# Second-layer attention, table path without row maxima: part of the bias addition moved to the PE through a split float32r bias, with the on-chip buffers resized to fit

A Trainium2 kernel in raw Bass, reviewed for correctness before it was run.

## The reference

~~~python
import numpy as np
import jax
import jax.numpy as jnp
def _softmax(x, axis=-1):
    return jax.nn.softmax(x, axis=axis)
def _gelu(x):
    return jax.nn.gelu(x, approximate=True)
def _silu(x):
    return jax.nn.silu(x)
def _sigmoid(x):
    return jax.nn.sigmoid(x)
def _layernorm(x, axis=-1, eps=1e-05):
    m = jnp.mean(x, axis=axis, keepdims=True)
    v = jnp.var(x, axis=axis, keepdims=True)
    return (x - m) / jnp.sqrt(v + eps)
def _scatter_add(tgt, idx, src, axis=0):
    return tgt.at[idx].add(src)
def _segment_sum(src, seg, n):
    return jax.ops.segment_sum(src, seg, n)
kernel_name = 'mk_seq_preln_d2_jaxref_r4_d2b7ec'
def setup_inputs(seed: int=0):
    np.random.seed(seed)
    _w = jnp.asarray
    def _L0_attn_setup():
        import jax, jax.numpy as jnp
        import numpy as np
        D_MODEL = 256
        NUM_HEADS = 16
        HEAD_DIM = D_MODEL // NUM_HEADS
        BATCH = 4
        SEQ = 512
        def circulant(x, c, b):
            d = c.shape[0]
            y = jnp.fft.irfft(jnp.fft.rfft(x, axis=-1) * jnp.fft.rfft(c), n=d, axis=-1)
            return y + b
        key = jax.random.key(seed)
        ks = jax.random.split(key, 9)
        scale = 1.0 / np.sqrt(D_MODEL)
        inp = {'x': jax.random.normal(ks[0], (BATCH, SEQ, D_MODEL), dtype=jnp.float32), 'wq_c': jax.random.normal(ks[1], (D_MODEL,), dtype=jnp.float32) * scale, 'wq_b': jnp.zeros((D_MODEL,), dtype=jnp.float32), 'wk_c': jax.random.normal(ks[2], (D_MODEL,), dtype=jnp.float32) * scale, 'wk_b': jnp.zeros((D_MODEL,), dtype=jnp.float32), 'wv_c': jax.random.normal(ks[3], (D_MODEL,), dtype=jnp.float32) * scale, 'wv_b': jnp.zeros((D_MODEL,), dtype=jnp.float32), 'wo_c': jax.random.normal(ks[4], (D_MODEL,), dtype=jnp.float32) * scale, 'wo_b': jnp.zeros((D_MODEL,), dtype=jnp.float32)}
        return inp
    _L0_attn_in = _L0_attn_setup()
    def _L0_ffn_setup():
        import jax, jax.numpy as jnp
        import numpy as np
        EPS = 0.05
        N_ITERS = 20
        TOP_K = 2
        def _sinkhorn(cost, n_iters=N_ITERS, epsilon=EPS):
            la = cost / epsilon
            for _ in range(n_iters):
                la = la - jax.scipy.special.logsumexp(la, axis=-1, keepdims=True)
                la = la - jax.scipy.special.logsumexp(la, axis=-2, keepdims=True)
            return jnp.exp(la)
        key = jax.random.key(seed)
        k0, k1, k2, k3, k4 = jax.random.split(key, 5)
        B, T, D, F, E = (2, 512, 256, 1024, 8)
        x = jax.random.normal(k0, (B, T, D), dtype=jnp.float32)
        gate_W = jax.random.normal(k1, (E, D), dtype=jnp.float32) * 0.02
        W_gate = jax.random.normal(k2, (E, F, D), dtype=jnp.float32) * 0.02
        W_up = jax.random.normal(k3, (E, F, D), dtype=jnp.float32) * 0.02
        W_down = jax.random.normal(k4, (E, D, F), dtype=jnp.float32) * 0.02
        return {'x': x, 'gate_W': gate_W, 'W_gate': W_gate, 'W_up': W_up, 'W_down': W_down}
    _L0_ffn_in = _L0_ffn_setup()
    def _L1_attn_setup():
        import jax, jax.numpy as jnp
        import numpy as np
        B, S, D = (2, 512, 256)
        H = 16
        K = 21
        HD = D // H
        def _tisa_bias(amplitudes, sharpness, offsets, seq_len):
            rel = jnp.arange(-(seq_len - 1), seq_len, dtype=jnp.float32)
            d = rel[None, None, :] - offsets[:, :, None]
            scores = amplitudes[:, :, None] * jnp.exp(-jnp.abs(sharpness)[:, :, None] * d * d)
            scores = scores.sum(axis=1)
            idx = jnp.arange(seq_len)
            rel_idx = idx[None, :] - idx[:, None] + (seq_len - 1)
            return scores[:, rel_idx]
        key = jax.random.key(seed)
        ks = jax.random.split(key, 7)
        x = jax.random.normal(ks[0], (B, S, D), dtype=jnp.float32)
        w_in = jax.random.normal(ks[1], (D, 3 * D), dtype=jnp.float32) * (1.0 / np.sqrt(D))
        w_gate = jax.random.normal(ks[2], (D, 2 * D), dtype=jnp.float32) * (1.0 / np.sqrt(D))
        b_gate = jnp.zeros((2 * D,), dtype=jnp.float32)
        amplitudes = jax.random.normal(ks[3], (H, K), dtype=jnp.float32) * 0.1
        sharpness = jax.random.uniform(ks[4], (H, K), dtype=jnp.float32, minval=0.05, maxval=0.3)
        max_fv, min_fv = (S // 2, 5)
        offsets = jax.random.uniform(ks[5], (H, K), dtype=jnp.float32, minval=-float(max_fv), maxval=float(max_fv))
        return {'x': x, 'w_in': w_in, 'w_gate': w_gate, 'b_gate': b_gate, 'amplitudes': amplitudes, 'sharpness': sharpness, 'offsets': offsets}
    _L1_attn_in = _L1_attn_setup()
    def _L1_ffn_setup():
        import jax, jax.numpy as jnp
        import numpy as np
        FP8_MAX = 448.0
        key = jax.random.key(seed)
        k_x, k_w, k_b = jax.random.split(key, 3)
        B, S, IN, OUT = (4, 2048, 256, 256)
        x = jax.random.normal(k_x, (B, S, IN), dtype=jnp.float32)
        w_fp32 = jax.random.normal(k_w, (OUT, IN), dtype=jnp.float32)
        weight_fp8 = w_fp32.astype(jnp.float8_e4m3fn).astype(jnp.float32)
        bias = jax.random.normal(k_b, (OUT,), dtype=jnp.float32)
        input_scale = jnp.ones((1,), dtype=jnp.float32)
        weight_scale = jnp.ones((1,), dtype=jnp.float32)
        return {'x': x, 'weight_fp8': weight_fp8, 'bias': bias, 'input_scale': input_scale, 'weight_scale': weight_scale}
    _L1_ffn_in = _L1_ffn_setup()
    _d = {'L0_attn_x': _L0_attn_in['x'], 'L0_attn_wq_c': _L0_attn_in['wq_c'], 'L0_attn_wq_b': _L0_attn_in['wq_b'], 'L0_attn_wk_c': _L0_attn_in['wk_c'], 'L0_attn_wk_b': _L0_attn_in['wk_b'], 'L0_attn_wv_c': _L0_attn_in['wv_c'], 'L0_attn_wv_b': _L0_attn_in['wv_b'], 'L0_attn_wo_c': _L0_attn_in['wo_c'], 'L0_attn_wo_b': _L0_attn_in['wo_b'], 'L0_ffn_gate_W': _L0_ffn_in['gate_W'], 'L0_ffn_W_gate': _L0_ffn_in['W_gate'], 'L0_ffn_W_up': _L0_ffn_in['W_up'], 'L0_ffn_W_down': _L0_ffn_in['W_down'], 'L1_attn_w_in': _L1_attn_in['w_in'], 'L1_attn_w_gate': _L1_attn_in['w_gate'], 'L1_attn_b_gate': _L1_attn_in['b_gate'], 'L1_attn_amplitudes': _L1_attn_in['amplitudes'], 'L1_attn_sharpness': _L1_attn_in['sharpness'], 'L1_attn_offsets': _L1_attn_in['offsets'], 'L1_ffn_weight_fp8': _L1_ffn_in['weight_fp8'], 'L1_ffn_bias': _L1_ffn_in['bias'], 'L1_ffn_input_scale': _L1_ffn_in['input_scale'], 'L1_ffn_weight_scale': _L1_ffn_in['weight_scale']}
    _x0 = _d['L0_attn_x']
    _d['L0_attn_x'] = jax.random.normal(jax.random.fold_in(jax.random.key(seed), 1), (4, 1024, 256), dtype=_x0.dtype)
    del _x0
    return _d
def reference(L0_attn_x, L0_attn_wq_c, L0_attn_wq_b, L0_attn_wk_c, L0_attn_wk_b, L0_attn_wv_c, L0_attn_wv_b, L0_attn_wo_c, L0_attn_wo_b, L0_ffn_gate_W, L0_ffn_W_gate, L0_ffn_W_up, L0_ffn_W_down, L1_attn_w_in, L1_attn_w_gate, L1_attn_b_gate, L1_attn_amplitudes, L1_attn_sharpness, L1_attn_offsets, L1_ffn_weight_fp8, L1_ffn_bias, L1_ffn_input_scale, L1_ffn_weight_scale):
    def _L0_attn_ref(x, wq_c, wq_b, wk_c, wk_b, wv_c, wv_b, wo_c, wo_b):
        import jax, jax.numpy as jnp
        import numpy as np
        D_MODEL = 256
        NUM_HEADS = 16
        HEAD_DIM = D_MODEL // NUM_HEADS
        BATCH = 4
        SEQ = 512
        def circulant(x, c, b):
            d = c.shape[0]
            y = jnp.fft.irfft(jnp.fft.rfft(x, axis=-1) * jnp.fft.rfft(c), n=d, axis=-1)
            return y + b
        bs, seq_len, dm = x.shape
        Q = circulant(x, wq_c, wq_b)
        K = circulant(x, wk_c, wk_b)
        V = circulant(x, wv_c, wv_b)
        Q = Q.reshape(bs, seq_len, NUM_HEADS, HEAD_DIM)
        K = K.reshape(bs, seq_len, NUM_HEADS, HEAD_DIM)
        V = V.reshape(bs, seq_len, NUM_HEADS, HEAD_DIM)
        scale = HEAD_DIM ** (-0.5)
        attn_logits = jnp.einsum('bqhd,bkhd->bhqk', Q, K) * scale
        attn_weights = jax.nn.softmax(attn_logits, axis=-1)
        out_heads = jnp.einsum('bhqk,bkhd->bqhd', attn_weights, V)
        out_merge = out_heads.reshape(bs, seq_len, dm)
        out = circulant(out_merge, wo_c, wo_b)
        return out
    def _L0_ffn_ref(x, gate_W, W_gate, W_up, W_down):
        import jax, jax.numpy as jnp
        import numpy as np
        EPS = 0.05
        N_ITERS = 20
        TOP_K = 2
        def _sinkhorn(cost, n_iters=N_ITERS, epsilon=EPS):
            la = cost / epsilon
            for _ in range(n_iters):
                la = la - jax.scipy.special.logsumexp(la, axis=-1, keepdims=True)
                la = la - jax.scipy.special.logsumexp(la, axis=-2, keepdims=True)
            return jnp.exp(la)
        B, T, D = x.shape
        xf = x.reshape(B * T, D)
        logits = xf @ gate_W.T
        pi = _sinkhorn(-logits)
        _, top_idx = jax.lax.top_k(pi, TOP_K)
        g = jnp.einsum('nd,efd->enf', xf, W_gate)
        u = jnp.einsum('nd,efd->enf', xf, W_up)
        y = jnp.einsum('enf,edf->end', jax.nn.silu(g) * u, W_down)
        n_ar = jnp.arange(xf.shape[0])
        out = jnp.zeros_like(xf)
        for k in range(TOP_K):
            out = out + y[top_idx[:, k], n_ar] * pi[:, k:k + 1]
        return out.reshape(B, T, D)
    def _L1_attn_ref(x, w_in, w_gate, b_gate, amplitudes, sharpness, offsets):
        import jax, jax.numpy as jnp
        import numpy as np
        B, S, D = (2, 512, 256)
        H = 16
        K = 21
        HD = D // H
        def _tisa_bias(amplitudes, sharpness, offsets, seq_len):
            rel = jnp.arange(-(seq_len - 1), seq_len, dtype=jnp.float32)
            d = rel[None, None, :] - offsets[:, :, None]
            scores = amplitudes[:, :, None] * jnp.exp(-jnp.abs(sharpness)[:, :, None] * d * d)
            scores = scores.sum(axis=1)
            idx = jnp.arange(seq_len)
            rel_idx = idx[None, :] - idx[:, None] + (seq_len - 1)
            return scores[:, rel_idx]
        b, s, d = x.shape
        proj = x @ w_in
        k, v, q = jnp.split(proj, 3, axis=-1)
        def heads(t):
            return t.reshape(b, s, H, HD).transpose(0, 2, 1, 3)
        q, k, v = (heads(q), heads(k), heads(v))
        scale = 1.0 / jnp.sqrt(jnp.float32(HD))
        scores = jnp.einsum('bhqd,bhkd->bhqk', q, k) * scale
        scores = scores + _tisa_bias(amplitudes, sharpness, offsets, s)[None]
        weights = jax.nn.softmax(scores, axis=-1)
        attn = jnp.einsum('bhqk,bhkd->bhqd', weights, v)
        out = attn.transpose(0, 2, 1, 3).reshape(b, s, d)
        gated = out @ w_gate + b_gate
        a, g = jnp.split(gated, 2, axis=-1)
        return a * jax.nn.sigmoid(g)
    def _L1_ffn_ref(x, weight_fp8, bias, input_scale, weight_scale):
        import jax, jax.numpy as jnp
        import numpy as np
        FP8_MAX = 448.0
        x_q = jnp.clip(x / input_scale, -FP8_MAX, FP8_MAX)
        x_dq = x_q.astype(jnp.float8_e4m3fn).astype(x.dtype) * input_scale
        w_dq = weight_fp8 * weight_scale
        out = jnp.einsum('bsi,oi->bso', x_dq, w_dq) + bias
        return out
    x = L0_attn_x
    x = x + _L0_attn_ref(_layernorm(x, axis=-1), L0_attn_wq_c, L0_attn_wq_b, L0_attn_wk_c, L0_attn_wk_b, L0_attn_wv_c, L0_attn_wv_b, L0_attn_wo_c, L0_attn_wo_b)
    x = x + _L0_ffn_ref(_layernorm(x, axis=-1), L0_ffn_gate_W, L0_ffn_W_gate, L0_ffn_W_up, L0_ffn_W_down)
    x = x + _L1_attn_ref(_layernorm(x, axis=-1), L1_attn_w_in, L1_attn_w_gate, L1_attn_b_gate, L1_attn_amplitudes, L1_attn_sharpness, L1_attn_offsets)
    x = x + _L1_ffn_ref(_layernorm(x, axis=-1), L1_ffn_weight_fp8, L1_ffn_bias, L1_ffn_input_scale, L1_ffn_weight_scale)
    return x
_drawn_inputs = setup_inputs
def setup_inputs(seed=0):
    import zlib
    import numpy as np
    out = dict(_drawn_inputs(seed))
    spreads = {'L0_attn_wq_b': (0.0, 0.397),
     'L0_attn_wk_b': (0.0, 2.0),
     'L0_attn_wv_b': (0.0, 0.1),
     'L0_attn_wo_b': (0.0, 0.1),
     'L1_attn_b_gate': (0.0, 0.1)}
    factors = {'L0_ffn_gate_W': 8.0,
     'L0_ffn_W_gate': 8.0,
     'L0_ffn_W_up': 8.0,
     'L0_ffn_W_down': 8.0,
     'L1_attn_amplitudes': 64.0,
     'L1_attn_sharpness': 64.0,
     'L1_attn_offsets': 57.49}
    for name, (base, spread) in spreads.items():
        noise = np.random.default_rng([zlib.crc32(name.encode()), seed]).standard_normal(out[name].shape)
        drawn = base * np.exp(spread * noise) if base else spread * noise
        out[name] = jnp.asarray(drawn.astype(out[name].dtype))
    for name, factor in factors.items():
        out[name] = (out[name] * factor).astype(out[name].dtype)
    return out
~~~

## The kernel before

This version passed the check below.

Parts that the change does not touch are left out, as marked.

~~~python
import numpy as np
from contextlib import ExitStack
import concourse.bass as bass
from concourse import mybir
FP32 = mybir.dt.float32
BF16 = mybir.dt.bfloat16
FP32R = mybir.dt.float32r
I32 = mybir.dt.int32
ALU = mybir.AluOpType
ACT = mybir.ActivationFunctionType
AX = mybir.AxisListType
P = 128
B, S, D = 4, 1024, 256
N = B * S
NT = N // P
BT = S // P
DC = D // P
H, HD = 16, 16
GH = 4
NG = H // GH
VW = HD + 1
EXPERTS, F = 8, 1024
FC = F // P
LN_EPS = 1e-5
SINKHORN_EPS, SINKHORN_ITERS = 0.05, 20
MOE_TILES = 2 * NT + EXPERTS - 1
SCORE_SCALE = HD ** -0.5
HALF = 512
Q_SLOTS = (0, 0, 0, 1, 1, 2)
K_SLOTS = (0, 1, 2, 0, 1, 0)
QK_ROWS = len(Q_SLOTS) * HD
MAX_PARTS = 3
FAST_RANGE = 60.0
TINY = 1.1754944e-38
class Done:
    def __init__(self, sem, step):
        self.sem, self.step, self.needed, self.value = sem, step, False, None
class Sem:
    def __init__(self, handle):
# ... lines 40 to 44 left out
    def number(self):
        count = 0
        for done in self.marks:
            if done.needed or done.step > 1:
                count += done.step
                done.value = count
class Queues:
    ENGINES = ("tensor", "vector", "scalar", "gpsimd", "sync")
    def __init__(self, nc, ctx, name="main"):
        self.nc, self.ctx, self.name = nc, ctx, name
        self.steps = {e: [] for e in self.ENGINES}
        self.done = {e: Sem(ctx.enter_context(nc.semaphore(f"{name}_{e}_done"))) for e in self.ENGINES}
        self.lanes = {}
        self.branches = []
    def _queue(self, engine, emit, after, done):
        waits = []
        for a in after:
            if a is not None:
                a.needed = True
                waits.append(a)
        self.steps[engine].append((emit, waits, done))
        return done
    def pe(self, emit, *after):
        return self._queue("tensor", emit, after, self.done["tensor"].mark())
    def dve(self, emit, *after):
# ... lines 70 to 74 left out
    def lane(self, name):
        if name not in self.lanes:
            self.lanes[name] = Sem(self.ctx.enter_context(self.nc.semaphore(f"{self.name}_{name}")))
# ... lines 78 to 105 left out
    def play(self, eng, name):
        waited = {}
        for emit, waits, done in self.steps[name]:
            for w in waits:
                if waited.get(w.sem, 0) < w.value:
                    eng.wait_ge(w.sem.handle, w.value)
                    waited[w.sem] = w.value
            if emit is not None:
                instruction = emit(eng)
                if done is not None and (done.needed or done.step > 1):
                    instruction.then_inc(done.sem.handle, done.step)
    def emit(self):
# ... lines 118 to 124 left out
LN_EXP = "natural_log_exp_and_others"
class Ring:
    def __init__(self, n):
        self.n, self.at, self.readers = n, 0, [()] * n
# ... lines 129 to 134 left out
class Arena:
    def __init__(self, nc):
        self.nc, self.stack = nc, ExitStack()
    def __call__(self, name, shape, dtype=FP32):
        return self.stack.enter_context(self.nc.sbuf_tensor(name, shape, dtype))
# ... lines 140 to 143 left out
def make_constants(m):
    q, sb = m.q, m.keep
    m.ident = sb("ident", [P, P])
    m.ident16 = sb("ident16", [P, P], BF16)
    m.ones = sb("ones", [P, P])
    m.head_ones = sb("head_ones", [P, P // HD], BF16)
    m.ones16 = sb("ones16", [P, P // HD], BF16)
    m.before = sb("before", [P, P])
    z = q.pool(lambda e: e.memset(m.ident[:, :], 0.0))
    z16 = q.pool(lambda e: e.memset(m.ident16[:, :], 0.0))
    o = q.pool(lambda e: e.memset(m.ones[:, :], 1.0))
    o16 = q.pool(lambda e: e.memset(m.ones16[:, :], 1.0))
    i1 = q.pool(lambda e: e.affine_select(out=m.ident[:, :], in_=m.ident[:, :], compare_op=ALU.not_equal,
                                          fill=1.0, base=0, pattern=[[-1, P]], channel_multiplier=1), z)
    i2 = q.pool(lambda e: e.affine_select(out=m.ident16[:, :], in_=m.ident16[:, :],
# ... lines 159 to 169 left out
def across(row, parts):
    return bass.AP(tensor=row.tensor, offset=row.offset, ap=[[0, parts], *[list(x) for x in row.ap]])
def layernorm(m, w, x, xn, *ready, factor=None):
    q = m.q
    stats, mv, v, y, t = w["stats"], w["mv"], w["v"], w["y"], w["t"]
    marks = [q.dve(lambda e, i=i: e.bn_stats(stats[:, i, :], x[:, i, :]), *ready) for i in range(BT)]
    marks = [q.dve(lambda e, i=i: e.bn_aggr(mv[:, i, :], stats[:, i, :]), marks[i]) for i in range(BT)]
    v1 = q.dve(lambda e: e.tensor_scalar(v[:, :], mv[:, :, 1], LN_EPS, None, ALU.add), marks[-1])
    l = q.act(lambda e: e.activation(y[:, :], v[:, :], ACT.Ln), v1)
    l = q.act(lambda e: e.activation(y[:, :], y[:, :], ACT.Exp, scale=-0.5), l)
    a = q.dve(lambda e: e.tensor_tensor(t[:, :], y[:, :], y[:, :], ALU.mult), l)
    a = q.dve(lambda e: e.tensor_tensor(t[:, :], t[:, :], v[:, :], ALU.mult), a)
    a = q.dve(lambda e: e.tensor_scalar(t[:, :], t[:, :], -0.5, 1.5, ALU.mult, ALU.add), a)
    a = q.dve(lambda e: e.tensor_tensor(y[:, :], y[:, :], t[:, :], ALU.mult), a)
    if factor is not None:
        a = q.dve(lambda e: e.tensor_scalar(y[:, :], y[:, :], factor, None, ALU.mult), a)
    for i in range(BT):
        last = q.dve(lambda e, i=i: e.tensor_scalar(xn[:, i, :], x[:, i, :], mv[:, i, 0:1], y[:, i:i + 1],
                                                    ALU.subtract, ALU.mult), a)
    return last
def layernorm_scratch(sb, name):
    return {"stats": sb(name + "stats", [P, BT, 6]), "mv": sb(name + "mv", [P, BT, 2]),
            "v": sb(name + "v", [P, BT]), "y": sb(name + "y", [P, BT]), "t": sb(name + "t", [P, BT])}
def transpose_batch(m, ring, src, dst, ready, dst_free=()):
    q = m.q
    out = []
    for c in range(DC):
        slot, free = ring.take()
        ps = m.psum[:, slot * S:(slot + 1) * S]
        for t in range(BT):
            tr = q.pe(lambda e, t=t, c=c, ps=ps: e.transpose(ps[:, t * P:(t + 1) * P],
                                                             src[:, t, c * P:(c + 1) * P], m.ident[:, :]),
                      ready, m.constants, *free)
        cp = q.act(lambda e, c=c, ps=ps: e.activation(dst[:, c, :], ps, ACT.Copy), tr, *dst_free)
        ring.free(slot, cp)
        out.append(cp)
    return out
def project(m, layer, open_batch, weights, biases, parts):
    q, nc = m.q, m.nc
    sb = Arena(nc)
    n = f"L{layer}_"
    w = [sb(n + f"w{i}", [P, DC, D]) for i in range(3)]
    b_qk = sb(n + "b_qk", [P, 2, DC])
    b_v = sb(n + "b_v", [P, D])
    x = sb(n + "x", [P, 2, BT, D])
    xn = sb(n + "xn", [P, 2, BT, D])
    xT = sb(n + "xT", [P, 2, DC, S])
    split = [sb(n + f"part{i}", [P, 2, S], BF16) for i in range(3)]
    rest = sb(n + "rest", [P, 2, S])
    square = sb(n + "square", [P, 2, S], BF16)
    lnw = layernorm_scratch(sb, n)
    nmax = m.norms
    got_w = [q.dma(n + "w_in", w[i][:, :, :], weights[i].rearrange("(c p) n -> p c n", p=P), queue="scalar")
             for i in range(3)][-1]
    if biases is None:
        zb = q.dve(lambda e: e.memset(b_qk[:, :, :], 0.0))
        zv = q.dve(lambda e: e.memset(b_v[:, :], 0.0))
        bias_ready = (zb, zv)
    else:
        for i in range(2):
            last = q.dma(n + "b_in", b_qk[:, i, :], biases[i], queue="scalar")
        last = q.dma(n + "b_in", b_v[:, :], across(biases[2], P), queue="scalar")
        bias_ready = (last,)
    ones_in = q.pool(lambda e: e.memset(m.v[:, :, :], 1.0))
    ring = Ring(4)
    x_ring, xT_ring, part_ring, rest_ring, square_ring = Ring(2), Ring(2), Ring(2), Ring(2), Ring(2)
    def fetch(b):
        xs, free = x_ring.take()
        return xs, open_batch(b, xs, x[:, xs, :, :], free)
    def normalise(fetched):
        xs, combine = fetched
        got, kept = combine()
        return xs, kept, layernorm(m, lnw, x[:, xs, :, :], xn[:, xs, :, :], got)
    def turn(xs, kept, normed):
# ... lines 244 to 250 left out
    for b in range(B):
# ... lines 252 to 254 left out
        for op in range(2):
            for c in range(DC):
                slot, free = ring.take()
                ps = m.psum[:, slot * S:(slot + 1) * S]
                for j in range(S // HALF):
                    for k in range(DC):
                        mm = q.pe(lambda e, op=op, c=c, j=j, k=k, ps=ps, ts=ts: e.matmul(
                            ps[:, j * HALF:(j + 1) * HALF], w[op][:, k, c * P:(c + 1) * P],
                            xT[:, ts, k, j * HALF:(j + 1) * HALF], start=(k == 0), stop=(k == DC - 1)),
                            got_w, *made, *free)
                bias = b_qk[:, op, c:c + 1]
                s, s_free = part_ring.take()
                hi = q.act(lambda e, s=s, ps=ps, bias=bias: e.activation(split[0][:, s, :], ps, ACT.Identity,
                                                                         bias=bias), mm, *bias_ready, *s_free)
                z, z_free = square_ring.take()
                sq = q.act(lambda e, z=z, s=s: e.activation(square[:, z, :], split[0][:, s, :], ACT.Square),
                           hi, *z_free)
                r, r_free = rest_ring.take()
                rs = q.dve(lambda e, s=s, r=r, ps=ps, bias=bias: e.scalar_tensor_tensor(
                    out=rest[:, r, :], in0=ps, scalar=bias, in1=split[0][:, s, :], op0=ALU.add,
                    op1=ALU.subtract), hi, *r_free)
                ring.free(slot, rs)
                mid = q.act(lambda e, s=s, r=r: e.activation(split[1][:, s, :], rest[:, r, :], ACT.Copy), rs)
                low = q.pool(lambda e, s=s, r=r: e.tensor_tensor(split[2][:, s, :], rest[:, r, :],
                                                                 split[1][:, s, :], ALU.subtract), mid, *s_free)
                rest_ring.free(r, low)
                sent = [q.dma(n + f"part_out{s}", parts[op, i, b, c * P:(c + 1) * P, :], split[i][:, s, :], done)
                        for i, done in enumerate((hi, mid, low))][-1]
                part_ring.free(s, sent, sq)
                def norms(op=op, c=c, b=b, z=z, sq=sq):
                    nslot, n_free = ring.take()
                    nps = m.psum[0:P // HD, nslot * S:(nslot + 1) * S]
                    for j in range(S // HALF):
                        nm = q.pe(lambda e, j=j: e.matmul(
                            nps[:, j * HALF:(j + 1) * HALF], m.head_ones[:, :],
                            square[:, z, j * HALF:(j + 1) * HALF], start=True, stop=True), sq, *n_free)
                    square_ring.free(z, nm)
                    mx = q.dve(lambda e: e.reduce_max(nmax[:, op, c * B + b:c * B + b + 1], nps, AX.X), nm)
# ... lines 293 to 300 left out
        for half in range(2):
            slot, free = ring.take()
            ps = m.psum[:, slot * S:(slot + 1) * S]
            for i in range(BT // 2):
                t = half * (BT // 2) + i
                for k in range(DC):
                    mm = q.pe(lambda e, i=i, t=t, k=k, ps=ps, ts=ts: e.matmul(
                        ps[:, i * D:(i + 1) * D], xT[:, ts, k, t * P:(t + 1) * P], w[2][:, k, :],
                        start=(k == 0), stop=(k == DC - 1)), *free)
# ... lines 310 to 321 left out
def load_tokens(m, x_dram):
    src = x_dram.rearrange("(b t p) d -> b p t d", p=P, t=BT)
    def open_batch(b, slot, x, free):
        got = m.q.dma(f"x_in{slot}", x, src[b, :, :, :], *free)
        return lambda: (got, ())
    return open_batch
def score_bound(m, layer, table_range):
    q = m.q
    s = m.bound
    a = q.dve(lambda e: e.tensor_tensor(s[0:H // DC, 0:DC * B], m.norms[:, 0, :], m.norms[:, 1, :], ALU.mult))
    a = q.dve(lambda e: e.reduce_max(s[0:H // DC, 8:9], s[0:H // DC, 0:DC * B], AX.X), a)
    t = q.pe(lambda e: e.transpose(m.psum[0:1, 0:H // DC], s[0:H // DC, 8:9],
                                   m.ident[0:H // DC, 0:H // DC]), a)
    a = q.dve(lambda e: e.reduce_max(s[0:1, 9:10], m.psum[0:1, 0:H // DC], AX.X), t)
    a = q.dve(lambda e: e.tensor_scalar(s[0:1, 9:10], s[0:1, 9:10], 1e-12, 1e15, ALU.max, ALU.min), a)
    a = q.act(lambda e: e.activation(s[0:1, 9:10], s[0:1, 9:10], ACT.Ln), a)
    a = q.act(lambda e: e.activation(s[0:1, 10:11], s[0:1, 9:10], ACT.Exp, scale=0.5), a)
    a = q.dve(lambda e: e.tensor_scalar(s[0:1, 10:11], s[0:1, 10:11], 1.01 * SCORE_SCALE, None, ALU.mult), a)
    if table_range is not None:
        hi = q.dve(lambda e: e.tensor_tensor(s[0:1, 11:12], s[0:1, 10:11], table_range[:, 0:1], ALU.add), a)
        lo = q.dve(lambda e: e.tensor_tensor(s[0:1, 12:13], s[0:1, 10:11], table_range[:, 1:2], ALU.add), a)
    else:
        hi = q.dve(lambda e: e.tensor_copy(s[0:1, 11:12], s[0:1, 10:11]), a)
        lo = q.dve(lambda e: e.tensor_copy(s[0:1, 12:13], s[0:1, 10:11]), a)
    a = q.dve(lambda e: e.tensor_tensor(s[0:1, 13:14], s[0:1, 11:12], s[0:1, 12:13], ALU.add), hi, lo)
    flag = q.dve(lambda e: e.tensor_scalar(m.flag[0:1, 0:1], s[0:1, 13:14], FAST_RANGE, None, ALU.is_le), a)
    b = q.pe(lambda e: e.matmul(m.psum[:, HALF:HALF + 1], m.ones[0:1, :], s[0:1, 11:12], start=True, stop=True), a)
    c = q.dve(lambda e: e.tensor_scalar(m.shift[:, 0:1], m.psum[:, HALF:HALF + 1], -1.0, None, ALU.mult), b)
    return flag, c
def attention(m, layer, parts, tables, om, order, row_max):
    q, nc = m.q, m.nc
    sb = Arena(nc)
    n = f"A{layer}{'r' if row_max else 'f'}_"
    rows = QK_ROWS + MAX_PARTS if row_max else QK_ROWS
    qa = sb(n + "qa", [P, 2, GH, S], BF16)
    ka = sb(n + "ka", [P, 2, GH, S], BF16)
    n_probs = 8
    probs = sb(n + "probs", [P, n_probs, S])
    o_sb = sb(n + "o_sb", [P, 2, S])
    rec = sb(n + "rec", [P, 2, BT, GH])
    TW = 2 * S - P
    if tables is not None:
        bias = sb(n + "bias", [P, 1 if row_max else 2, GH, TW])
        if row_max:
            mirrored = sb(n + "mirrored", [P, 1, GH, TW])
    s_ring, p_ring, qk_ring, o_ring, t_ring = Ring(3), Ring(n_probs), Ring(2), Ring(2), Ring(1 if row_max else 2)
    O = m.psum[:, 3 * S:4 * S]
    o_free = ()
    src = parts.rearrange("o i b (h d) t -> o i b d h t", d=HD)
    q.load_tables(LN_EXP)
    if row_max:
        nm = sb(n + "nm", [P, GH * BT])
        rm = sb(n + "rm", [GH * BT, P])
        rmp = sb(n + "rmp", [GH * BT, MAX_PARTS, P], BF16)
        one = q.pool(lambda e: e.memset(ka[QK_ROWS:P, :, :, :], 1.0))
    def load(g, b):
        s, free = qk_ring.take()
        for op, slots, dst in ((0, Q_SLOTS, qa), (1, K_SLOTS, ka)):
            for r, part in enumerate(slots):
                got = q.dma(n + f"qk_in{s}", dst[r * HD:(r + 1) * HD, s, :, :],
                            src[op, part, b, :, g * GH:(g + 1) * GH, :], *free)
        return s, got
    def load_table(g):
        s, free = t_ring.take()
        for i in range(GH):
            for which, dst in enumerate((bias, mirrored) if row_max else (bias,)):
                row = tables[which, g * GH + i, :]
                got = q.dma(n + f"bias_in{s}", dst[:, s, i, :],
                            bass.AP(tensor=row.tensor, offset=row.offset, ap=[[1, P], [1, TW]]), *free)
        return s, got
    todo = []
    def finish(g, b, os_, moved):
        slot, free = s_ring.take()
        ps = m.psum[:, slot * S:(slot + 1) * S]
        for t in range(BT):
            tr = q.pe(lambda e, t=t, os_=os_, ps=ps: e.transpose(
                ps[:, t * P:(t + 1) * P], o_sb[:, os_, t * P:(t + 1) * P], m.ident[:, :]), moved, *free)
        v = ps.rearrange("p (t i c) -> p t i c", i=GH, c=P // GH)
        rc = q.dve(lambda e, v=v, os_=os_: e.reciprocal(rec[:, os_, :, :], v[:, :, :, HD]), tr)
        r = rec[:, os_, :, :]
        r = bass.AP(tensor=r.tensor, offset=r.offset, ap=[*[list(a) for a in r.ap], [0, HD]])
        nr = q.dve(lambda e, v=v, r=r, g=g, b=b: e.tensor_tensor(
            om[:, b * BT:(b + 1) * BT, g * GH * HD:(g + 1) * GH * HD].rearrange("p t (i d) -> p t i d", d=HD),
            v[:, :, :, 0:HD], r, ALU.mult), rc)
        s_ring.free(slot, nr)
        o_ring.free(os_, nr)
    def find_row_max(b, s, got, t_slot, t_got):
        for i in range(GH):
            for t in range(BT):
                slot, free = s_ring.take()
                ps = m.psum[:, slot * S:(slot + 1) * S]
                for j in range(S // HALF):
                    mm = q.pe(lambda e, i=i, t=t, j=j, ps=ps: e.matmul(
                        ps[:, j * HALF:(j + 1) * HALF], qa[0:QK_ROWS, s, i, t * P:(t + 1) * P],
                        ka[0:QK_ROWS, s, i, j * HALF:(j + 1) * HALF], start=True, stop=True), got, *free)
                if tables is not None:
                    row = mirrored[:, t_slot, i, P * t:P * t + S][:, ::-1]
                    mm = q.dve(lambda e, ps=ps, row=row: e.scalar_tensor_tensor(
                        out=ps, in0=ps, scalar=SCORE_SCALE, in1=row, op0=ALU.mult, op1=ALU.add), mm, t_got)
                mx = q.dve(lambda e, i=i, t=t, ps=ps: e.tensor_reduce(
                    out=nm[:, i * BT + t:i * BT + t + 1], in_=ps, axis=AX.X, op=ALU.max, negate=True), mm)
                s_ring.free(slot, mx)
        if tables is not None:
            mx = q.dve(lambda e: e.tensor_scalar(nm[:, :], nm[:, :], 1.0 / SCORE_SCALE, None, ALU.mult), mx)
        slot, free = s_ring.take()
        ps = m.psum[:, slot * S:(slot + 1) * S]
        tr = q.pe(lambda e: e.transpose(ps[0:GH * BT, 0:P], nm[:, :], m.ident[:, :]), mx, *free)
        a = q.dve(lambda e: e.tensor_copy(rmp[:, 0, :], ps[0:GH * BT, 0:P]), tr)
        a = q.dve(lambda e: e.tensor_tensor(rm[:, :], ps[0:GH * BT, 0:P], rmp[:, 0, :], ALU.subtract), a)
        s_ring.free(slot, a)
        a = q.dve(lambda e: e.tensor_copy(rmp[:, 1, :], rm[:, :]), a)
        a = q.dve(lambda e: e.tensor_tensor(rmp[:, 2, :], rm[:, :], rmp[:, 1, :], ALU.subtract), a)
        for i in range(MAX_PARTS):
            row = QK_ROWS + i
            got = q.dma(n + "max_in", qa[row:row + 1, s, :, :].rearrange("a h t -> a (h t)"),
                        rmp[:, i, :], a)
        q.dve(lambda e: e.memset(rm[:, 0:1], 0.0), got)
# ... lines 439 to 441 left out
    table_of, tables_at = {}, {}
    if tables is not None:
        table_of[groups[0][0]] = load_table(groups[0][0])
    quads = []
    state = {}
    def queue_pv(j):
        nonlocal o_free
        g, b, kt, slots, exps = quads[0]
        for i in range(GH):
            h = g * GH + i
            pv = q.pe(lambda e, i=i, j=j, h=h, kt=kt, b=b, sl=slots[i]: e.matmul(
                O[32 * i:32 * (i + 1), j * HALF:(j + 1) * HALF],
                m.v[:, b * BT + kt, h * VW:h * VW + 32], probs[:, sl, j * HALF:(j + 1) * HALF],
                start=(kt == 0), stop=(kt == BT - 1)), *exps, *(o_free if kt == 0 else ()))
        if j == 0:
            return
        quads.pop(0)
        for sl in slots:
            p_ring.free(sl, pv)
        if kt == BT - 1:
            os_, free = o_ring.take()
            if tables is None:
                moved = q.dve(lambda e, os_=os_: e.tensor_copy(o_sb[:, os_, :], O), pv, *free)
            else:
                moved = q.act(lambda e, os_=os_: e.activation(o_sb[:, os_, :], O, ACT.Copy), pv, *free)
            o_free = (moved,)
            todo.append([g, b, os_, moved])
    def drain():
        while quads:
            for j in range(S // HALF):
                queue_pv(j)
        while todo:
            finish(*todo.pop(0))
    for at, (g, b) in enumerate(groups):
        s, got = loads.pop(at)
        ready = (got,)
        t_slot = None
        if tables is not None:
            if g not in table_of:
                table_of[g] = load_table(g)
            t_slot, t_got = table_of[g]
        if row_max:
            drain()
            ready = (got, find_row_max(b, s, got, t_slot, t_got if tables is not None else None), one)
        for kt in range(BT):
            slots, exps = [], []
            for i in range(GH):
                slot, free = s_ring.take()
                ps = m.psum[:, slot * S:(slot + 1) * S]
                for j in range(S // HALF):
                    mm = q.pe(lambda e, i=i, j=j, kt=kt, s=s, ps=ps: e.matmul(
                        ps[:, j * HALF:(j + 1) * HALF], ka[0:rows, s, i, kt * P:(kt + 1) * P],
                        qa[0:rows, s, i, j * HALF:(j + 1) * HALF], start=True, stop=True), *ready, *free)
                sl, p_free = p_ring.take()
                shift = {} if row_max else {"bias": m.shift[:, 0:1]}
                if tables is None:
                    ex = q.act(lambda e, sl=sl, ps=ps, shift=shift: e.activation(
                        probs[:, sl, :], ps, ACT.Exp, scale=SCORE_SCALE, **shift), mm, *p_free)
                    s_ring.free(slot, ex)
                else:
                    row = bias[:, t_slot, i, P * kt:P * kt + S][:, ::-1]
                    biased = q.dve(lambda e, sl=sl, ps=ps, row=row: e.scalar_tensor_tensor(
                        out=probs[:, sl, :], in0=ps, scalar=SCORE_SCALE, in1=row, op0=ALU.mult, op1=ALU.add),
                        mm, t_got, *p_free)
                    s_ring.free(slot, biased)
                    ex = q.act(lambda e, sl=sl, shift=shift: e.activation(
                        probs[:, sl, :], probs[:, sl, :], ACT.Exp, **shift), biased)
                slots.append(sl)
                exps.append(ex)
                if i >= 2 and quads:
                    queue_pv(i - 2)
                if i == 3 and kt == 2 and todo:
                    finish(*todo.pop(0))
            quads.append((g, b, kt, slots, exps))
            if kt == 0 and at + 1 < len(groups):
                loads[at + 1] = load(*groups[at + 1])
                g1 = groups[at + 1][0]
                if tables is not None and not row_max and g1 not in table_of:
                    table_of[g1] = load_table(g1)
        qk_ring.free(s, mm)
        if tables is not None and not any(x[0] == g for x in groups[at + 1:]):
            t_ring.free(t_slot, biased)
    drain()
    q.barrier()
    sb.close()
def widen(ap, n):
    return bass.AP(tensor=ap.tensor, offset=ap.offset, ap=[*[list(a) for a in ap.ap], [0, n]])
def repeat(ap, n):
    a = [list(x) for x in ap.ap]
    return bass.AP(tensor=ap.tensor, offset=ap.offset, ap=[a[0], [0, n], *a[1:]])
def close_first_attention(m, om, x_dram, wo_dram, bo_dram, gate_dram, x1_dram, rows_dram, la):
    q = m.q
# ... lines 534 to 545 left out
    got_w = q.dma("close_w", gate[:, :, :], gate_dram.rearrange("(c p) n -> p c n", p=P))
    ring = Ring(4)
    x_ring, x1_ring, omT_ring, xnT_ring = Ring(3), Ring(3), Ring(2), Ring(2)
    x_src = x_dram.rearrange("(b t p) d -> b p t d", p=P, t=BT)
    x1_dst = x1_dram.rearrange("(b t p) d -> b p t d", p=P, t=BT)
    def open_batch(b):
# ... lines 552 to 558 left out
        for half in range(2):
            slot, free = ring.take()
            ps = m.psum[:, slot * S:(slot + 1) * S]
            for i in range(BT // 2):
                t = half * (BT // 2) + i
                for k in range(DC):
                    mm = q.pe(lambda e, i=i, t=t, k=k, ps=ps, o=o: e.matmul(
                        ps[:, i * D:(i + 1) * D], omT[:, o, k, t * P:(t + 1) * P], wo[:, k, :],
                        start=(k == 0), stop=(k == DC - 1)), *made, got_w, *free)
# ... lines 568 to 579 left out
    def route_batch(b, normed):
# ... lines 581 to 584 left out
        for t in range(BT):
            for k in range(DC):
                mm = q.pe(lambda e, t=t, k=k, ps=ps, o=o: e.matmul(
                    ps[:, t * EXPERTS:(t + 1) * EXPERTS], xnT[:, o, k, t * P:(t + 1) * P], gate[:, k, :],
                    start=(k == 0), stop=(k == DC - 1)), *made, *free)
# ... lines 590 to 601 left out
def sinkhorn(m, la, pi, beside):
# ... lines 603 to 605 left out
    E = EXPERTS
# ... lines 607 to 619 left out
    for _ in range(SINKHORN_ITERS):
        next(beside, None)
        a = q.dve(lambda e: e.reduce_max(mx[:, :], la[:, :, :], AX.X), a)
        a = q.dve(lambda e: e.tensor_tensor(la[:, :, :], la[:, :, :], widen(mx[:, :], E), ALU.subtract), a)
        a = q.act(lambda e: e.activation(ex[:, :, :], la[:, :, :], ACT.Exp), a)
        a = q.dve(lambda e: e.reduce_sum(sm[:, :], ex[:, :, :], AX.X), a)
        a = q.act(lambda e: e.activation(sm[:, :], sm[:, :], ACT.Ln), a)
        a = q.dve(lambda e: e.tensor_tensor(la[:, :, :], la[:, :, :], widen(sm[:, :], E), ALU.subtract), a)
        a = q.dve(lambda e: e.reduce_max(cm[:, :], by_expert, AX.X), a)
        a = q.pe(lambda e: e.transpose(ps_t, cm[:, :], m.ident[:, :]), a)
        a = q.dve(lambda e: e.reduce_max(gm[:, :], ps_t, AX.X), a)
        a = q.dve(lambda e: e.tensor_scalar(dg[:, :], m.ident[0:E, 0:E], gm[:, 0:1], None, ALU.mult), a)
        a = q.pe(lambda e: e.matmul(ps_m, m.ones[0:E, :], dg[:, :], start=True, stop=True), a)
        a = q.dve(lambda e: e.tensor_tensor(la[:, :, :], la[:, :, :], repeat(ps_m, NT), ALU.subtract), a)
        a = q.act(lambda e: e.activation(ex[:, :, :], la[:, :, :], ACT.Exp), a)
        a = q.dve(lambda e: e.reduce_sum(cs[:, :], ex[:, :, :].rearrange("p t e -> p e t"), AX.X), a)
        a = q.pe(lambda e: e.matmul(ps_s, m.ones[:, :], cs[:, :], start=True, stop=True), a)
        a = q.act(lambda e: e.activation(cl[:, :], ps_s, ACT.Ln), a)
        a = q.dve(lambda e: e.tensor_tensor(la[:, :, :], la[:, :, :], repeat(cl[:, :], NT), ALU.subtract), a)
    for _ in beside:
        pass
# ... lines 641 to 643 left out
W_BUFS = 2
AHEAD = W_BUFS + 1
def route(m, pi, slots, tokens, plan):
    q = m.q
    sb = Arena(m.nc)
    E = EXPERTS
# ... lines 650 to 670 left out
    J = MOE_TILES
# ... lines 672 to 683 left out
    r0 = q.pool(lambda e: e.iota(rank[:, :], pattern=[[-1, E]], base=E, channel_multiplier=0,
                                 allow_small_or_imprecise_dtypes=True))
    j0 = q.pool(lambda e: e.iota(j_iota[:, :], pattern=[[1, J]], base=0, channel_multiplier=0,
                                 allow_small_or_imprecise_dtypes=True))
    c0 = q.pool(lambda e: e.iota(count_up[:, :], pattern=[[1, P]], base=0, channel_multiplier=0,
                                 allow_small_or_imprecise_dtypes=True))
    j0 = q.pool(lambda e: e.iota(name[:, :], pattern=[[1, NT]], base=0, channel_multiplier=NT,
                                 allow_small_or_imprecise_dtypes=True), j0, c0)
    a = q.dve(lambda e: e.tensor_scalar(eq[:, :, :], pi[:, :, :], TINY, None, ALU.is_ge), r0, j0)
    a = q.dve(lambda e: e.tensor_tensor(key[:, :, :], pi[:, :, :], eq[:, :, :], ALU.mult), a)
# ... lines 694 to 704 left out
    flat = both[:, :, :].rearrange("p t e -> p (t e)")
    p1 = q.pe(lambda e: e.matmul(m.psum[:, 0:NT * E], m.before[:, :], flat, start=True, stop=True), a)
    p2 = q.pe(lambda e: e.matmul(m.psum[:, HALF:HALF + NT * E], m.ones[:, :], flat, start=True, stop=True), a)
    a = q.dve(lambda e: e.tensor_copy(pos[:, :, :].rearrange("p t e -> p (t e)"), m.psum[:, 0:NT * E]), p1)
    a = q.dve(lambda e: e.tensor_copy(total[:, :, :].rearrange("p t e -> p (t e)"),
# ... lines 710 to 718 left out
    a = q.dve(lambda e, cur=cur: e.tensor_tensor(pos[:, :, :], pos[:, :, :], cur[:, :, :], ALU.add), a)
    a = q.dve(lambda e: e.tensor_tensor(pos[:, :, :], pos[:, :, :], total[:, :, :], ALU.subtract), a)
    a = q.dve(lambda e, count=count: e.tensor_scalar(tiles_i[:, :], count, float(P - 1), None, ALU.add), a)
    a = q.dve(lambda e: e.tensor_scalar(tiles_i[:, :], tiles_i[:, :], P.bit_length() - 1, None,
# ... lines 723 to 728 left out
    for k in range(AHEAD):
        of = follower[:, k - 1, :] if k else seat[:, :]
        a = q.dve(lambda e, of=of: e.tensor_tensor(later[:, :, :], repeat(seat[:, :], E), widen(of, E), ALU.is_gt), a)
        a = q.dve(lambda e: e.tensor_tensor(later[:, :, :], later[:, :, :], repeat(score[:, :], E), ALU.mult), a)
# ... lines 733 to 742 left out
    end = cur
    a = q.dve(lambda e, end=end: e.tensor_tensor(tiles[:, :], end[:, :], tiles[:, :], ALU.subtract), a)
    a = q.dve(lambda e: e.scalar_tensor_tensor(out=pos[:, :, :], in0=repeat(tiles[:, :], NT), scalar=float(P),
                                               in1=pos[:, :, :], op0=ALU.mult, op1=ALU.add), a)
# ... lines 747 to 754 left out
    h = q.dve(lambda e: e.tensor_copy(place[:, :, :], place_i[:, :, :]), h)
    hot_ring = Ring(n_hot)
    T = m.psum[:, 2 * HALF:2 * HALF + MOE_TILES]
    for i in range(2 * NT):
# ... lines 759 to 761 left out
        t_hot = q.dve(lambda e, s=s, i=i: e.tensor_scalar(tile_hot[:, s, :], count_up[:, 0:MOE_TILES],
                                                          place[:, 0, i:i + 1], name[:, i % NT:i % NT + 1],
                                                          ALU.is_equal, ALU.mult), h)
        mm = q.pe(lambda e, s=s, i=i: e.matmul(T, row_hot[:, s, :], tile_hot[:, s, :], start=(i == 0),
                                               stop=(i == 2 * NT - 1)), r_hot, t_hot)
        hot_ring.free(s, mm)
# ... lines 768 to 795 left out
EXPERT, SECOND, THIRD, FOURTH, IS_NEW, BUFFER, OTHER_BUFFER = range(7)
ROW_BUFS = 6
def experts(m, tokens, plan, weights, rows_dram, queue_y):
    q = m.q
    sb = Arena(m.nc)
    WIDE = 2 * DC * F + FC * D
    DOWN_AT = 2 * DC * F
# ... lines 803 to 811 left out
    J = MOE_TILES
    GU = m.psum[:, 0:2 * F].rearrange("p (a f) -> p a f", a=2)
    HT = m.psum[:, 2 * F:3 * F]
    XT = m.psum[:, 3 * F:3 * F + DC * P]
    Y = m.psum[:, 3 * F + HALF:3 * F + HALF + D]
    x_ring, xT_ring, y_ring = Ring(ROW_BUFS), Ring(2), Ring(2)
    buffer_of = {}
    def planned(eng, row, j):
        return eng.value_load(plan[0:1, row, j:j + 1], min_val=0, max_val=(1 if row == IS_NEW else
                                                                           W_BUFS - 1 if row >= BUFFER else
                                                                           EXPERTS - 1))
    def fetch_first(row, buf, a, b, lane, *after):
# ... lines 824 to 826 left out
    def fetch(j, cond, after):
        def emit(e):
            only_if = {"cond": planned(e, IS_NEW, j) > 0} if cond else {}
            return e.dma_start(w_raw[:, bass.ds(planned(e, OTHER_BUFFER, j), 1), :],
                               weights[bass.ds(planned(e, FOURTH, j), 1), :, :].rearrange("e p n -> p e n"),
                               **only_if)
        return q.dma_by("sync", "weights_in", emit, after)
    def high_part(j, a, b, got, *free, flag=None, is_set=1):
        got.needed = True
        def emit(e):
            buf = bass.ds(planned(e, OTHER_BUFFER, j), 1)
# ... lines 838 to 873 left out
    def wait_for_weights(j):
# ... lines 875 to 887 left out
        q.steps["tensor"].append((emit, [], None))
    def product(j, out, left, at, n, start, stop, ready, free):
        for i, (part, w) in enumerate(((0, w_high), (0, w_low), (1, w_high))):
            def emit(e, part=part, w=w, i=i):
                moving = w[:, bass.ds(buffer(e, j), 1), at:at + n].rearrange("p a n -> p (a n)")
                return e.matmul(out, left[part].bitcast(FP32R), moving.bitcast(FP32R),
                                start=start and i == 0, stop=stop and i == 2)
            mm = q.pe(emit, *ready, *free)
        return mm
    def up_product(j, which, o, ready, free):
        for half in range(F // HALF):
            for c in range(DC):
# ... lines 900 to 903 left out
    def turn_hidden(done):
# ... lines 905 to 913 left out
        return l
    def down(j, ready):
        nonlocal Y_free, hT_free
        for f in range(FC):
# ... lines 918 to 1001 left out
def bias_tables(m, sb, amplitudes, sharpness, offsets, tables_dram, table_range):
# ... lines 1003 to 1005 left out
    R = H * terms // groups
    W = 2 * S
# ... lines 1008 to 1042 left out
    L = W - 1
# ... lines 1044 to 1162 left out
def build_program(nc, ctx, t, out_dram):
# ... lines 1164 to 1166 left out
    m.psum = ctx.enter_context(nc.psum_tensor("psum", [P, 8 * HALF], FP32))[:, :]
    def scratch(name, shape, dtype=FP32):
        return nc.dram_tensor(name, shape, dtype, kind="Internal").ap()
# ... lines 1170 to 1181 left out
    slots = m.keep("slots", [P, 2, NT], I32)
    def attend(layer, om, tables, order):
        main = m.q
        paths = []
# ... lines 1186 to 1226 left out
def kernel(**inputs):
# ... lines 1228 to 1261 left out
    for name, value in laid.items():
        value = np.ascontiguousarray(value)
        arrays[f"in_{name}"] = value
        tensors[name] = nc.dram_tensor(f"in_{name}", value.shape, mybir.dt.from_np(value.dtype),
                                       kind="ExternalInput").ap()
    out = nc.dram_tensor("out_x", [N, D], FP32, kind="ExternalOutput").ap()
# ... lines 1268 to 1272 left out
~~~

## The change

In the fast path of the biased attention, the vector engine adds the bias table to every score tile. This version takes that work off it for head 0 of each group at key tiles 5, 6 and 7. The bias is prescaled by `1.0 / SCORE_SCALE`, split into two float32r parts, and accumulated onto the QK product in PSUM by two identity matmuls, so the scalar engine can exponentiate straight from PSUM. SBUF for the parts and a float32r identity comes from cutting `probs` to seven slots and `o_sb`/`rec` to one.

~~~diff
--- before.py
+++ after.py
@@ -203,8 +203,10 @@
         cp = q.act(lambda e, c=c, ps=ps: e.activation(dst[:, c, :], ps, ACT.Copy), tr, *dst_free)
         ring.free(slot, cp)
         out.append(cp)
     return out
+PE_BIASED = (5, 6, 7)
+PARTS_FROM = P * PE_BIASED[0]
 def project(m, layer, open_batch, weights, biases, parts):
     q, nc = m.q, m.nc
     sb = Arena(nc)
     n = f"L{layer}_"
@@ -354,18 +356,22 @@
     n = f"A{layer}{'r' if row_max else 'f'}_"
     rows = QK_ROWS + MAX_PARTS if row_max else QK_ROWS
     qa = sb(n + "qa", [P, 2, GH, S], BF16)
     ka = sb(n + "ka", [P, 2, GH, S], BF16)
-    n_probs = 8
+    n_probs, n_out = (8, 2) if tables is None or row_max else (7, 1)
     probs = sb(n + "probs", [P, n_probs, S])
-    o_sb = sb(n + "o_sb", [P, 2, S])
-    rec = sb(n + "rec", [P, 2, BT, GH])
+    o_sb = sb(n + "o_sb", [P, n_out, S])
+    rec = sb(n + "rec", [P, n_out, BT, GH])
     TW = 2 * S - P
     if tables is not None:
         bias = sb(n + "bias", [P, 1 if row_max else 2, GH, TW])
         if row_max:
             mirrored = sb(n + "mirrored", [P, 1, GH, TW])
-    s_ring, p_ring, qk_ring, o_ring, t_ring = Ring(3), Ring(n_probs), Ring(2), Ring(2), Ring(1 if row_max else 2)
+        else:
+            bias_parts = sb(n + "bias_parts", [P, 2, TW - PARTS_FROM])
+            ident_r = sb(n + "ident_r", [P, P])
+            ident_ready = q.dve(lambda e: e.tensor_copy(ident_r[:, :].bitcast(FP32R), m.ident[:, :]))
+    s_ring, p_ring, qk_ring, o_ring, t_ring = Ring(3), Ring(n_probs), Ring(2), Ring(n_out), Ring(1 if row_max else 2)
     O = m.psum[:, 3 * S:4 * S]
     o_free = ()
     src = parts.rearrange("o i b (h d) t -> o i b d h t", d=HD)
     q.load_tables(LN_EXP)
@@ -388,8 +394,16 @@
                 row = tables[which, g * GH + i, :]
                 got = q.dma(n + f"bias_in{s}", dst[:, s, i, :],
                             bass.AP(tensor=row.tensor, offset=row.offset, ap=[[1, P], [1, TW]]), *free)
         return s, got
+    def split_bias(t_slot, got, free):
+        b0 = bias[:, t_slot, 0, PARTS_FROM:TW]
+        h = q.dve(lambda e: e.tensor_scalar(bias_parts[:, 0, :].bitcast(FP32R), b0, 1.0 / SCORE_SCALE, None,
+                                            ALU.mult), got, *free)
+        return q.dve(lambda e: e.scalar_tensor_tensor(
+            out=bias_parts[:, 1, :].bitcast(FP32R), in0=b0, scalar=1.0 / SCORE_SCALE, in1=bias_parts[:, 0, :],
+            op0=ALU.mult, op1=ALU.subtract), h)
+    parts_of, parts_free = None, ()
     todo = []
     def finish(g, b, os_, moved):
         slot, free = s_ring.take()
         ps = m.psum[:, slot * S:(slot + 1) * S]
@@ -479,23 +493,34 @@
         if tables is not None:
             if g not in table_of:
                 table_of[g] = load_table(g)
             t_slot, t_got = table_of[g]
+            if not row_max and parts_of != g:
+                parts_of, parts_got = g, split_bias(t_slot, t_got, parts_free)
         if row_max:
             drain()
             ready = (got, find_row_max(b, s, got, t_slot, t_got if tables is not None else None), one)
         for kt in range(BT):
             slots, exps = [], []
             for i in range(GH):
                 slot, free = s_ring.take()
                 ps = m.psum[:, slot * S:(slot + 1) * S]
+                by_pe = tables is not None and not row_max and i == 0 and kt in PE_BIASED
                 for j in range(S // HALF):
-                    mm = q.pe(lambda e, i=i, j=j, kt=kt, s=s, ps=ps: e.matmul(
+                    mm = q.pe(lambda e, i=i, j=j, kt=kt, s=s, ps=ps, by_pe=by_pe: e.matmul(
                         ps[:, j * HALF:(j + 1) * HALF], ka[0:rows, s, i, kt * P:(kt + 1) * P],
-                        qa[0:rows, s, i, j * HALF:(j + 1) * HALF], start=True, stop=True), *ready, *free)
+                        qa[0:rows, s, i, j * HALF:(j + 1) * HALF], start=True, stop=not by_pe), *ready, *free)
+                    for part in range(2 if by_pe else 0):
+                        to = P * kt + S - j * HALF - PARTS_FROM
+                        mm = q.pe(lambda e, j=j, ps=ps, part=part, to=to: e.matmul(
+                            ps[:, j * HALF:(j + 1) * HALF], ident_r[:, :].bitcast(FP32R),
+                            bias_parts[:, part, to - HALF:to][:, ::-1].bitcast(FP32R), start=False,
+                            stop=(part == 1)), parts_got, ident_ready)
+                if by_pe:
+                    parts_free = (mm,)
                 sl, p_free = p_ring.take()
                 shift = {} if row_max else {"bias": m.shift[:, 0:1]}
-                if tables is None:
+                if tables is None or by_pe:
                     ex = q.act(lambda e, sl=sl, ps=ps, shift=shift: e.activation(
                         probs[:, sl, :], ps, ACT.Exp, scale=SCORE_SCALE, **shift), mm, *p_free)
                     s_ring.free(slot, ex)
                 else:
~~~

## The check

The check is the build for the chip, then a run in the instruction-level simulator with its race detector on. The run must end, and the outputs must be finite and agree with the reference within bounds. The ways it can end:

A. it passes
B. a data race: two accesses to the same memory (SBUF, PSUM or DRAM) that nothing orders, a PSUM bank conflict among them
C. a semaphore race: a wait that different increments can meet, or an increment or clear that is not ordered with a wait and can change what the wait sees
D. deadlock or hang: instructions wait on each other for ever, whether the build finds the cycle, the simulator stops, or the run times out
E. NaN or inf turns up in an output or on the way
F. wrong values: finite, but they differ from the reference by more than the check allows
G. a read of memory that was never written or still holds another tile's data, or an access out of bounds
H. the build refuses the kernel: no space, an operand or instruction that the hardware rules do not allow, or a check of the builder such as low-precision accumulation
I. the chip stops the program with an error

## The review, before the run

**Probability slots, now seven.** This is the riskiest place. `p_ring` hands out a slot per head, four per key tile. The writer is the DVE `biased` op, or ACT directly when `by_pe`; ACT then exponentiates. The readers are the PV matmuls of `queue_pv`.

A quad's slots are released only by its second half: `if j == 0: return`, then `p_ring.free(sl, pv)`. That second half is queued by `if i >= 2 and quads: queue_pv(i - 2)` at `i == 3` of the next key tile, after that trip's `p_ring.take()`.

Number the takes T = 4·kt + i, with slot = T mod 7. Key tile 0 holds slots 0–3, and key tile 1 takes 4, 5, 6. At `i == 3`, T = 7 takes slot 0 again while quad 0 still holds it.

`Ring.take` is not shown. Its readers start as `()`, and `free` is what installs new ones. So `p_free` here is the empty initial tuple, and on later trips that or the readers of an older quad.

PE order in that trip is: PV `j=0` of quad 0, score matmul `i=3`, PV `j=1` of quad 0. The DVE write of `probs[:, sl, :]` waits for `mm`, the score matmul. The TensorE page says matmuls complete in program order, so PV `j=0` is behind it. PV `j=1` comes after `mm` on the PE and reads `probs[:, 0, 512:1024]`.

PV `j=1` waits only for quad 0's `exps`, and the DVE op does not wait for it. Nothing orders that PE read against the DVE write of the same bytes, or against the in-place `Exp` that follows.

The conflict recurs at `i == 3` of every key tile that follows another quad. For `i` = 0, 1, 2, T−7 belongs to the quad two tiles back, already freed. With eight slots T−8 was always two tiles back, so eight was the exact minimum. Timing may still deliver old values to the PE, but the race detector needs only the missing order.

**Is the path executed?** It depends on `FAST_RANGE`. Q and K norms give a bound near 12 per side. With offsets spread by 57.49, only some 20 table terms fall in range, so the table spans perhaps 25. The sum is around 50 against 60, so the fast path is likely taken.

**Output slot, now one.** Safe. It is taken at `kt == 0` of the next group, and `finish` is queued at `kt == 2`, before the next take. `moved` waits for `nr`. `rec` is ordered through `tr` and `moved`.

**Bias parts.** Safe. The second op waits for `h`, and the matmuls wait for `parts_got` and `ident_ready`. Rewriting at a group change waits for `parts_free`, the last reading matmul, and earlier ones precede it on the PE. The table slot's release through a later DVE `biased` covers the reads in `split_bias`.

**Indices.** Safe. The old column for query x is P·kt+S−1−x. The new slice `[to - HALF:to]` reversed gives the same. It spans 0 (kt=5, j=1) to 1280 (kt=7, j=0), and `TW - PARTS_FROM` is 1280.

**PSUM group.** Safe. The QK matmul has `start=True`, and both identity matmuls have `start=False` in the same bank and columns. The PSUM page's `has_written` rule makes them add. `s_ring` is freed by `ex`, the only later reader.

**Numerics.** 1/SCORE_SCALE is exactly 4, and `scale=SCORE_SCALE` on `Exp` undoes it. High plus remainder in float32r keeps the bias close to fp32. The identity is exact.

**Build.** Each float32r operand is written through a float32r view, and 512-column float32r matmuls already appear in `product`. The reversed moving operand is new on the PE, a small doubt.

SBUF use grows by 10752 − 8320 = 2432 bytes per partition over the old fast path, about 1 KiB above the row-max path. By estimate the total is near 207 of 208 KiB.

**Least trust:** `n_probs` of 7 against the take-before-free order at `i == 3`.

Chances: A 4%, B 84%, C 1%, D 1%, E 1%, F 3%, G 1%, H 5%, I 0%.
Forecast: B.

## The result

The version failed with a data race.

~~~text
RaceCondition: Single-core race (core 0)
WRITE(A1f_probs) without proper synchronization with prior op READ(A1f_probs) which is PE instruction #7163, but this WRITE is only synchronized with PE instructions through #7162.
Prior Instruction I-23322 :  PE Matmult out=[dt.float32@psum_set+3584:[[4096, 32], [1, 512]]] in=[dt.float32@A1f_probs_set+512:[[7168, 128], [1, 512]], dt.float32@v1_set:[[9216, 128], [1, 32]]] start_tensor_calc=True stop_tensor_calc=False tile_size=(128, 32) tile_position=(0, 0) 
Current Instruction I-35635 : DVE TensorScalarPtr wait:S[a1shift_tensor_done]>=8 out=[dt.float32@A1f_probs_set:[[7168, 128], [1, 1024]]] in=[dt.float32@psum_set+1024:[[4096, 128], [1, 1024]], 0.25, dt.float32@A1f_bias_set+6911:[[15360, 128], [-1, 1024]]] op0=AluOpType.mult reverse0=False op1=AluOpType.add reverse1=False apply_transpose=False is_tensor_scalar_addr=False is_scalar_tensor_tensor=True is_tensor_tensor_scan=False negate_second_output=False  update:S[a1shift_vector_done]++1
~~~

## The repair

A later version passed the same check. Against the failing version:

~~~diff
--- before.py
+++ after.py
@@ -511,36 +511,36 @@
                         qa[0:rows, s, i, j * HALF:(j + 1) * HALF], start=True, stop=not by_pe), *ready, *free)
                     for part in range(2 if by_pe else 0):
                         to = P * kt + S - j * HALF - PARTS_FROM
                         mm = q.pe(lambda e, j=j, ps=ps, part=part, to=to: e.matmul(
                             ps[:, j * HALF:(j + 1) * HALF], ident_r[:, :].bitcast(FP32R),
                             bias_parts[:, part, to - HALF:to][:, ::-1].bitcast(FP32R), start=False,
                             stop=(part == 1)), parts_got, ident_ready)
                 if by_pe:
                     parts_free = (mm,)
+                if i >= 2 and quads:
+                    queue_pv(i - 2)
                 sl, p_free = p_ring.take()
                 shift = {} if row_max else {"bias": m.shift[:, 0:1]}
                 if tables is None or by_pe:
                     ex = q.act(lambda e, sl=sl, ps=ps, shift=shift: e.activation(
                         probs[:, sl, :], ps, ACT.Exp, scale=SCORE_SCALE, **shift), mm, *p_free)
                     s_ring.free(slot, ex)
                 else:
                     row = bias[:, t_slot, i, P * kt:P * kt + S][:, ::-1]
                     biased = q.dve(lambda e, sl=sl, ps=ps, row=row: e.scalar_tensor_tensor(
                         out=probs[:, sl, :], in0=ps, scalar=SCORE_SCALE, in1=row, op0=ALU.mult, op1=ALU.add),
                         mm, t_got, *p_free)
                     s_ring.free(slot, biased)
                     ex = q.act(lambda e, sl=sl, shift=shift: e.activation(
                         probs[:, sl, :], probs[:, sl, :], ACT.Exp, **shift), biased)
                 slots.append(sl)
                 exps.append(ex)
-                if i >= 2 and quads:
-                    queue_pv(i - 2)
                 if i == 3 and kt == 2 and todo:
                     finish(*todo.pop(0))
             quads.append((g, b, kt, slots, exps))
             if kt == 0 and at + 1 < len(groups):
                 loads[at + 1] = load(*groups[at + 1])
                 g1 = groups[at + 1][0]
                 if tables is not None and not row_max and g1 not in table_of:
                     table_of[g1] = load_table(g1)
         qk_ring.free(s, mm)
~~~

## Which parts matter

Each of these was run through the same check:

- only the part of the repair at lines 536 to 537 (from `if i >= 2 and quads:`) of the failing version: failed with a data race ("RaceCondition: Single-core race (core 0) / READ(A0f_probs) without proper synchronization with prior op WRITE(A0f_probs) which is Activation instruction #582, but this READ is only synchronized with Activation instructions through #581. / Prior Instruction I-41019 : ACT Activation wait:S[a0shift_tensor_done]>=510 out=[dt.float32@A0f_probs_set+5120:[[8192, 128], [1, 1024]]] in=[dt.float32@psum_set+2048:[[4096, 128], [1, 1024]], dt.float32@shift_set:[[1, 128], [1, 1]], 0.25, 0] func=ActivationFunctionType.Exp  update:S[a0shift_scalar_done]++1")

## Why

**The fault.** The change cuts `n_probs` from 8 to 7 on the table path without row maxima, but `p_ring.take()` still ran before `queue_pv(i - 2)` within a trip. Only the `j == 1` call of `queue_pv` frees slots (`if j == 0: return`, then `p_ring.free(sl, pv)`), and inside the key-tile loop it runs at `i == 3`; `drain()` makes the remaining calls.

**The arithmetic.** Number the takes T = 4·kt + i within the first group. Seven slots make T = 7 (kt = 1, i = 3) take slot 0, which T = 0 still holds. The quad of key tile 0 had not yet been freed, so `p_free` did not name its PV matmuls. At every `i == 3`, T − 7 is head 0 of the previous quad. With eight slots, T − 8 lies two quads back, already freed.

**The message agrees, field by field.**
- The current instruction writes `A1f_probs_set` at offset 0, which is slot 0. Its bias offset 6911 is 3·1920 + 128·1 + 1023: head 3, key tile 1, table slot 0. Its input `psum_set+1024` is score slot 1, and 7 mod 3 = 1.
- Its wait `S[a1shift_tensor_done]>=8` fits the eighth score tile. It is the wait on `mm`, with no wait on a PV.
- The prior read is at `A1f_probs_set+512`, with `v1_set` at offset 0 and output `psum_set+3584` (3·1024 + 512). That is head 0, key tile 0, second half.

In code order the second-half PV of head 0 is queued straight after the last score matmul of T = 7. This fits #7163 just after #7162. PE order puts the read after `mm`, and the DVE's only wait on the PE here is for `mm`, so nothing orders the write against the read.

**The repair.** The diff moves one two-line block ahead of `p_ring.take()`. At `i == 3` the previous quad is now freed with `pv`, its last matmul, before slot 0 is taken. `p_free` then carries `pv`, and `biased` waits for it through `*p_free`. PE matmuls complete in order, so waiting for `pv` also covers the PV of head 0.

This is a cure: the missing wait now exists. The relative order of score and PV matmuls on the PE is unchanged. Nothing else is in the diff. The bias parts, the identity, the single output slot and the buffer sizes stayed as they were, and that version passed.

**The part run.** Lines 536 to 537 alone only delete the old call. The PVs are then queued only by `drain()`, so slots are reused long before they are read. That run fails in `A0f_probs`, in the first layer, where there are eight slots. The ACT write at +5120 is slot 5, and its wait for 510 fits T = 509 counted over all groups, since 509 mod 8 = 5.

That failure is therefore a different race, made by the deletion, and it says nothing directly about the layer 1 race. The inserted call alone was not run. By the code it would queue the `j = 0` PV twice at `i == 2`. The two halves belong together as one move.

**Not settled.** No run shows whether the simulated values were wrong in the failing version. Going back to eight slots without the move would also remove the early reuse by this arithmetic, but whether SBUF has room for it is not shown (not run).

## On a chip

It could do harm: the DVE may overwrite columns 512 to 1023 of slot 0 with the next tile's biased scores before or while the PE reads the old probabilities, which would give wrong attention output, with nothing in the kernel to report it. This rests on the code, which has no wait between the two, and on the Trainium skill's "Trainium Architecture — The Big Picture", which says that engines run in parallel and that unsynchronised access to the same memory is a real hazard. How often timing would hide it is not shown.

## The review in hindsight

The review forecast B and named the right place. The deciding step was counting takes against frees: "At `i == 3`, T = 7 takes slot 0 again while quad 0 still holds it." It then placed the score matmul between the two PV halves on the PE and concluded that the DVE's wait on `mm` covers `j=0` but not `j=1`. The tool reported exactly that pair: a read starting at +512, a write to slot 0, and a gap of one PE instruction.

Its remark that eight slots were "the exact minimum" also holds for that order of takes and frees, and it explains why the earlier version did not have this race. The places it called safe (the single output slot, the bias parts, the reversed slice, the PSUM group) are all unchanged in the version that passed.

The paragraph on whether the path is executed rests on rough estimates of the score and table ranges. The forecast needed that path to be taken, and the message, which names `A1f_probs` and the `a1shift` semaphores, fits that. There is no real flaw in the argument about the slots.

## What to carry to other kernels

When a ring is made smaller, count takes against frees in code order over one full period: at each take that reuses a slot for a compute engine's write, every reader of the old contents must be covered by what was handed to `free`, or by a wait or an explicit drain that already stands before the write. A ring sized exactly to its schedule has no slack, and dropping one slot turns a take-before-free order into an unordered overwrite. Moving the release ahead of the take, so that the writer receives the wait, cured it here; deleting the later release without adding the earlier one produced another race.
